# Top-eight search and match-replace pass over the run index row in the vector engine's constant setup

A Trainium2 kernel in raw Bass, reviewed for correctness before it was run.

## The reference

~~~python
import numpy as np
import jax
import jax.numpy as jnp
def _softmax(x, axis=-1):
    return jax.nn.softmax(x, axis=axis)
def _gelu(x):
    return jax.nn.gelu(x, approximate=True)
def _silu(x):
    return jax.nn.silu(x)
def _sigmoid(x):
    return jax.nn.sigmoid(x)
def _layernorm(x, axis=-1, eps=1e-05):
    m = jnp.mean(x, axis=axis, keepdims=True)
    v = jnp.var(x, axis=axis, keepdims=True)
    return (x - m) / jnp.sqrt(v + eps)
def _scatter_add(tgt, idx, src, axis=0):
    return tgt.at[idx].add(src)
def _segment_sum(src, seg, n):
    return jax.ops.segment_sum(src, seg, n)
kernel_name = 'mk_gnn_preln_d2_gnn_r8_08af9c'
def setup_inputs(seed: int=0):
    np.random.seed(seed)
    _w = jnp.asarray
    def _rec_inputs():
        import jax
        import jax.numpy as jnp
        _gk = jax.random.key(seed)
        x = -0.000202 + 1 * jax.random.normal(jax.random.fold_in(_gk, 1), (12500, 64), jnp.float32)
        _s = jax.random.randint(jax.random.fold_in(_gk, 2), (200000,), 0, 12500, jnp.int32)
        _d = jax.random.randint(jax.random.fold_in(_gk, 3), (200000,), 0, 12500, jnp.int32)
        _loop = jnp.arange(12500, dtype=jnp.int32)
        src = jnp.concatenate([_s, _d, _loop])
        dst = jnp.concatenate([_d, _s, _loop])
        _o = jnp.argsort(dst, stable=True)
        src = src[_o]
        dst = dst[_o]
        return (x, src, dst)
    x, src, dst = _rec_inputs()
    def _L0_gnn_setup():
        import jax, jax.numpy as jnp
        import numpy as np
        N_SRC = 12500
        N_EDGES = 125000
        IN_FEATS = 64
        N_CLASSES = 64
        key = jax.random.key(seed)
        k1, k2, k3, k4, k5 = jax.random.split(key, 5)
        x = jax.random.normal(k1, (N_SRC, IN_FEATS), dtype=jnp.float32)
        W_self = jax.random.normal(k2, (IN_FEATS, N_CLASSES), dtype=jnp.float32) / np.sqrt(IN_FEATS)
        W_neigh = jax.random.normal(k3, (IN_FEATS, N_CLASSES), dtype=jnp.float32) / np.sqrt(IN_FEATS)
        b = jnp.zeros((N_CLASSES,), dtype=jnp.float32)
        src = jax.random.randint(k4, (N_EDGES,), 0, N_SRC, dtype=jnp.int32)
        dst = jax.random.randint(k5, (N_EDGES,), 0, N_SRC, dtype=jnp.int32)
        return {'x': x, 'W_self': W_self, 'W_neigh': W_neigh, 'b': b, 'src': src, 'dst': dst, 'num_dst': N_SRC}
    _L0_gnn_all = _L0_gnn_setup()
    _L0_gnn_in = {k: v for k, v in _L0_gnn_all.items() if k in ('W_self', 'W_neigh', 'b')}
    del _L0_gnn_all
    def _L1_gnn_setup():
        import jax, jax.numpy as jnp
        import numpy as np
        N_NODES = 12500
        N_EDGES = 125000
        D = 64
        H = 128
        key = jax.random.key(seed)
        ks = jax.random.split(key, 12)
        x = jax.random.normal(ks[0], (N_NODES, D), dtype=jnp.float32)
        start = jax.random.randint(ks[1], (N_EDGES,), 0, N_NODES)
        end = jax.random.randint(ks[2], (N_EDGES,), 0, N_NODES)
        def w(k, fan_in, shape):
            return jax.random.normal(k, shape, dtype=jnp.float32) / jnp.sqrt(jnp.float32(fan_in))
        We1 = w(ks[3], 2 * D, (2 * D, H))
        be1 = jnp.zeros((H,), jnp.float32)
        We2 = w(ks[4], H, (H, 1))
        be2 = jnp.zeros((1,), jnp.float32)
        Wn1 = w(ks[5], 3 * D, (3 * D, H))
        bn1 = jnp.zeros((H,), jnp.float32)
        Wn2 = w(ks[6], H, (H, D))
        bn2 = jnp.zeros((D,), jnp.float32)
        return {'x': x, 'start': start, 'end': end, 'We1': We1, 'be1': be1, 'We2': We2, 'be2': be2, 'Wn1': Wn1, 'bn1': bn1, 'Wn2': Wn2, 'bn2': bn2}
    _L1_gnn_all = _L1_gnn_setup()
    _L1_gnn_in = {k: v for k, v in _L1_gnn_all.items() if k in ('We1', 'be1', 'We2', 'be2', 'Wn1', 'bn1', 'Wn2', 'bn2')}
    del _L1_gnn_all
    return {'x': x, 'src': src, 'dst': dst, 'L0_gnn_W_self': _L0_gnn_in['W_self'], 'L0_gnn_W_neigh': _L0_gnn_in['W_neigh'], 'L0_gnn_b': _L0_gnn_in['b'], 'L1_gnn_We1': _L1_gnn_in['We1'], 'L1_gnn_be1': _L1_gnn_in['be1'], 'L1_gnn_We2': _L1_gnn_in['We2'], 'L1_gnn_be2': _L1_gnn_in['be2'], 'L1_gnn_Wn1': _L1_gnn_in['Wn1'], 'L1_gnn_bn1': _L1_gnn_in['bn1'], 'L1_gnn_Wn2': _L1_gnn_in['Wn2'], 'L1_gnn_bn2': _L1_gnn_in['bn2']}
def reference(x, src, dst, L0_gnn_W_self, L0_gnn_W_neigh, L0_gnn_b, L1_gnn_We1, L1_gnn_be1, L1_gnn_We2, L1_gnn_be2, L1_gnn_Wn1, L1_gnn_bn1, L1_gnn_Wn2, L1_gnn_bn2):
    import jax
    import jax.numpy as jnp
    def _L0_gnn_ref(x, W_self, W_neigh, b, src, dst, num_dst):
        import jax, jax.numpy as jnp
        import numpy as np
        N_SRC = 12500
        N_EDGES = 125000
        IN_FEATS = 64
        N_CLASSES = 64
        msgs = x[src]
        summed = jax.ops.segment_sum(msgs, dst, num_segments=num_dst)
        deg = jax.ops.segment_sum(jnp.ones((src.shape[0],), x.dtype), dst, num_segments=num_dst)
        h_neigh = summed / jnp.maximum(deg, 1.0)[:, None]
        h_dst = x[:num_dst]
        h = h_dst @ W_self + h_neigh @ W_neigh + b
        return jax.nn.relu(h)
    def _L1_gnn_ref(x, start, end, We1, be1, We2, be2, Wn1, bn1, Wn2, bn2):
        import jax, jax.numpy as jnp
        import numpy as np
        N_NODES = 12500
        N_EDGES = 125000
        D = 64
        H = 128
        n = x.shape[0]
        xs = x[start]
        edge_inputs = jnp.concatenate([xs, x[end]], axis=1)
        h = jax.nn.relu(edge_inputs @ We1 + be1)
        e = jax.nn.sigmoid(h @ We2 + be2)
        m = e * xs
        m_sum = jax.ops.segment_sum(m, end, num_segments=n)
        m_max = jax.ops.segment_max(m, end, num_segments=n)
        m_max = jnp.where(jnp.isneginf(m_max), jnp.float32(0.0), m_max)
        messages = jnp.concatenate([m_max, m_sum], axis=-1)
        node_inputs = jnp.concatenate([messages, x], axis=1)
        h2 = jax.nn.relu(node_inputs @ Wn1 + bn1)
        x_out = h2 @ Wn2 + bn2 + x
        return x_out
    h = jnp.maximum(_layernorm(x, axis=-1), 0.0)
    x = x + _L0_gnn_ref(h, L0_gnn_W_self, L0_gnn_W_neigh, L0_gnn_b, src, dst, 12500)
    h = jnp.maximum(_layernorm(x, axis=-1), 0.0)
    x = x + _L1_gnn_ref(h, src, dst, L1_gnn_We1, L1_gnn_be1, L1_gnn_We2, L1_gnn_be2, L1_gnn_Wn1, L1_gnn_bn1, L1_gnn_Wn2, L1_gnn_bn2)
    return x
_drawn_inputs = setup_inputs
def setup_inputs(seed=0):
    import zlib
    import numpy as np
    out = dict(_drawn_inputs(seed))
    spreads = {'L0_gnn_b': (0.0, 0.1),
     'L1_gnn_be1': (0.0, 0.1),
     'L1_gnn_bn1': (0.0, 0.415),
     'L1_gnn_bn2': (0.0, 0.1)}
    factors = {}
    for name, (base, spread) in spreads.items():
        noise = np.random.default_rng([zlib.crc32(name.encode()), seed]).standard_normal(out[name].shape)
        drawn = base * np.exp(spread * noise) if base else spread * noise
        out[name] = jnp.asarray(drawn.astype(out[name].dtype))
    for name, factor in factors.items():
        out[name] = (out[name] * factor).astype(out[name].dtype)
    return out
~~~

## The kernel before

This version passed the check below.

Parts that the change does not touch are left out, as marked.

~~~python
from contextlib import ExitStack
import concourse.bass as bass
from concourse import mybir
F32 = mybir.dt.float32
BF16 = mybir.dt.bfloat16
I32 = mybir.dt.int32
ALU = mybir.AluOpType
ACT = mybir.ActivationFunctionType
AX = mybir.AxisListType
P = 128
EPS = 1e-5
SLOTS = 4
STAGES = 2
STAGE_COLS = 16
GROUP_COLS = STAGES * STAGE_COLS
PLACES = GROUP_COLS // SLOTS
STAGE_CHUNKS = STAGE_COLS // SLOTS
RUN = 64
BINS = 64
PARTS = 5
PCOLS = 2
REC = 4
PIECES = 3
PAIRS = P // 2
SUBS = 4
SUB_PAIRS = PAIRS // SUBS
BANK_PAIRS = 4
PAIR_GROUPS = PAIRS // BANK_PAIRS
BANK = 512
FAR = 128.0
XSEMS = 16
# ... lines 32 to 49 left out
def gnn_kernel(nc, x, src, dst, w_self, w_neigh, b0, we1, be1, we2, be2, wn1, bn1, wn2, bn2, out):
    N, D = x.shape
    E = src.shape[0]
    H = we1.shape[1]
    T = -(-N // P)
    NP = T * P
    ZROW = NP
    NROWS = NP + 1
    FULL = N // T
    REST = N - FULL * T
    ROW = max(r for r in range(1, T * D // (PARTS * PCOLS) + 1) if E % r == 0)
    TOP = E // ROW
    PASS = PARTS * PCOLS
    SITER = -(-(T + 1) // PASS)
    SCOLS = SITER * PASS
    THALF = 7
    TITER = T // (2 * THALF)
    FIRST = 4 * THALF
    assert TITER * 2 * THALF == T and T <= P and THALF * (SLOTS + 1) >= GROUP_COLS
    SRC_ROWS = -(-(E + RUN) // RUN)
    SRC_PAD = SRC_ROWS * RUN - E
    MAXCOLS = E + T * (SLOTS + 1)
    MAXCHUNKS = MAXCOLS // SLOTS + T
    MAXBLOCKS = E // RUN + T + 1
    STREAM = (MAXCOLS // RUN + 3 + THALF) * RUN
    def dram(name, shape, dt):
        return nc.dram_tensor(name, shape, dt).ap()
# ... lines 77 to 80 left out
    WORDS = 2 * D + REC
    records = dram("records", (NP, WORDS), F32)
    stream = dram("stream", (P, STREAM), I32)
    WROW = D + H
    OWN = H + 2 * D
    own_rows = dram("own_rows", (P, T * OWN), F32)
    hA_table = dram("hA_table", (NROWS, WROW), F32)
    with ExitStack() as ctx:
        def sb(name, shape, dt=F32):
            return ctx.enter_context(nc.sbuf_tensor(name, shape, dt))
        def psum(name, shape):
            return ctx.enter_context(nc.psum_tensor(name, shape, F32))
        def sem(name):
            return ctx.enter_context(nc.semaphore(name))
# ... lines 95 to 123 left out
        HOT_LO, HOT_HI = 2 * SUB_PAIRS * P, 2 * SUB_PAIRS * 2 * T
# ... lines 125 to 149 left out
        sstage = sb("sstage", [P, PARTS, PCOLS], I32)
        cols = sb("cols", [P, T])
        cols2 = sb("cols2", [P, T])
        cols3 = sb("cols3", [P, T])
# ... lines 154 to 162 left out
        iota_bin = sb("iota_bin", [P, BINS])
        iota_run = sb("iota_run", [P, RUN])
        iota_i = sb("iota_i", [P, RUN], I32)
        q_i = sb("q_i", [P, SCOLS], I32)
        bin_tot = sb("bin_tot", [P, BINS])
# ... lines 168 to 339 left out
        TAB_DMAS = 16 * 2
        X_DMAS = 16 * (2 if REST else 1)
        W_DMAS = 16 * 14
# ... lines 343 to 345 left out
        def _(pool):
            pool.iota(q_i[:, :], pattern=[[1, SCOLS]], base=0, channel_multiplier=T).then_inc(s_const, 1)
            pool.iota(iota_i[:, :], pattern=[[1, RUN]], base=0, channel_multiplier=0).then_inc(s_const, 1)
            pool.iota(tile_i[:, :], pattern=[[0, 1]], base=1, channel_multiplier=P).then_inc(s_const, 1)
            pool.iota(iota_p[:, :], pattern=[[1, P]], base=0, channel_multiplier=0).then_inc(s_const, 1)
# ... lines 351 to 376 left out
                    for k in range(THALF):
                        gather(runs[:, h, k, :], src_pad[:, :], tstage[:, h, k, 1:2], axis=1).then_inc(s_land[h], 16)
            pool.wait_ge(s_ctl, 4)
            with pool.If(highest_degree(pool) > RUN):
                with pool.Fori(0, T) as i:
                    n, before = tile_blocks(pool, i)
                    with pool.Fori(0, n) as b:
                        wait_alone(pool, s_blk, before + b + 1)
                        gather(runs[:, 0, 0, :], src_pad[:, :], tstage[:, 0, 0, 1:2], axis=1).then_inc(s_blkl, 16)
            def gather_layer(ly, table, places, ready, ready_at):
                pool.wait_ge(ready, ready_at)
                with pool.Fori(0, groups(pool)) as g:
                    for h in range(STAGES):
                        wait_alone(pool, ly.staged[h], 16 * (g + 1))
                        for c in range(STAGE_CHUNKS * h, STAGE_CHUNKS * (h + 1)):
                            wait_alone(pool, ly.used, g * GROUP_COLS + (c + 1) * SLOTS)
                            for s in range(SLOTS):
                                col = (c * SLOTS + s) % STAGE_COLS
                                gather(places[:, c * SLOTS + s, :], table[:, :],
                                       stage[:, h, col:col + 1]).then_inc(ly.got[c], 16)
            pool.wait_ge(s_h0w, H0_DMAS)
            with pool.If(highest_degree(pool) > RUN):
                with pool.Fori(0, T) as i:
                    n, before = tile_more(pool, i)
                    with pool.Fori(0, n) as b:
                        wait_alone(pool, s_xidx, before + b + 2)
                        for k in range(RUN):
                            gather(ring0[:, k, :], h0_table[:, :], xidx[:, k:k + 1]).then_inc(s_xgot[k % XSEMS], 16)
            with pool.Fori(0, T // 2) as j:
                for c in range(2):
                    wait_alone(pool, s_abs, j * 4 + (2 * c + 2))
                    pool.indirect_dma_start(
                        hA_table[:, :], bass.IndirectOffsetOnAxis(ap=node_id[:, c, 0:1], axis=0),
                        node[:, c, H + D:H + D + WROW], None).then_inc(s_hAw[c], 16)
            for c in range(2):
                pool.wait_ge(s_hAw[c], 16 * (T // 2))
            gather_layer(l1, hA_table, ring1, s_row, 16)
            with pool.Fori(0, TITER) as it:
                for h in range(2):
                    wait_alone(pool, s_outs, 4 * it + 2 * h + 2)
                    for k in range(THALF):
                        pool.indirect_dma_start(
                            out[:, :], bass.IndirectOffsetOnAxis(ap=out_idx[:, h, k, 0:1], axis=0),
                            out_rows[:, h, k, :], None, bounds_check=N - 1,
                            oob_is_err=False).then_inc(s_outw[h], 16)
            for h in range(2):
                pool.wait_ge(s_outw[h], 16 * THALF * TITER)
        @block.sync
        def _(sp):
            with nc.allow_non_contiguous_dma(reason="every ROW-th entry of the sorted list"):
                sp.dma_start(dst_top[:], dst_rows[:, 0:1].rearrange("a b -> (a b)")).then_inc(s_topd, 16)
            sp.wait_ge(s_topd, 16)
            sp.dma_start(top_i[:, :], dst_top[:].unsqueeze(0).to_broadcast([P, TOP])).then_inc(s_top, 16)
            sp.wait_ge(s_zero, 2)
            sp.dma_start(x_nodes[0:FULL], x[0:FULL * T, :].rearrange("(p t) d -> p t d", p=FULL)).then_inc(s_x, 16)
            if REST:
                sp.dma_start(x_nodes[FULL:FULL + 1, 0:REST], x[FULL * T:N, :].unsqueeze(0)).then_inc(s_x, 16)
            flat_src = src_pad.rearrange("a b -> (a b)")
            sp.dma_start(flat_src[0:E], src[:]).then_inc(s_tab, 16)
            sp.dma_start(flat_src[E:E + SRC_PAD].unsqueeze(0), src_tail[0:1, :]).then_inc(s_tab, 16)
            for h in range(2):
                sp.wait_ge(s_recw[h], 16 * THALF * TITER)
            ranks = records.rearrange("(p t) w -> p t w", p=P)
            sp.dma_start(ranked_f[:, 0:FIRST, :], ranks[:, 0:FIRST, 2 * D:WORDS]).then_inc(s_rank[0], 16)
            sp.wait_ge(s_rank[0], 16)
            sp.dma_start(ranked_f[:, FIRST:T, :], ranks[:, FIRST:T, 2 * D:WORDS]).then_inc(s_rank[1], 16)
            sp.wait_ge(s_ctl, 4)
            sp.sem_inc(s_rfree, 2)
            def write_tiles(it, h):
                _, before = tile_slots(sp, it * (2 * THALF) + h * THALF)
                wait_alone(sp, s_mask, it * (2 * THALF) + (h + 1) * THALF)
                sp.dma_start(stream[:, bass.ds(before, THALF * RUN)], runs_m[:, h, :]).then_inc(s_wr, 16)
                wait_alone(sp, s_wr, it * 32 + 16 * (h + 1))
                sp.sem_inc(s_rfree, 1)
            with sp.Fori(0, TITER - 1) as it:
                for h in range(2):
                    write_tiles(it, h)
            for h in range(2):
                write_tiles(TITER - 1, h)
            with sp.If(highest_degree(sp) > RUN):
                with sp.Fori(0, T) as i:
                    n, before = tile_blocks(sp, i)
                    _, slots_before = tile_slots(sp, i)
                    with sp.Fori(0, n) as b:
                        wait_alone(sp, s_blkm, before + b + 1)
                        col = nc.s_assert_within(slots_before + b * RUN, 0, STREAM - RUN,
                                                 skip_runtime_bounds_check_because="a tile's blocks start before its end")
                        sp.dma_start(stream[:, bass.ds(col, RUN)], runs_m[:, 0, 0:RUN]).then_inc(s_blkw, 16)
                        wait_alone(sp, s_blkw, (before + b + 1) * 16)
            slots = sp.value_load(tot[0:1, 0:1], min_val=T, max_val=MAXCOLS)
            sp.dma_start(stream[:, bass.ds(slots, RUN)], zcols[:, :]).then_inc(s_wr, 16)
            sp.wait_ge(s_wr, 16 * (T // THALF + 1))
            def relay_layer(ly, mirror):
                n = groups(sp)
                with sp.Fori(0, n) as g:
                    for h in range(STAGES):
                        for c in range(STAGE_CHUNKS * h, STAGE_CHUNKS * (h + 1)):
                            sp.wait_ge(ly.got[c], 16 * SLOTS * (g + 1))
                            if mirror and c == 0:
                                sp.dma_start(ring1[:, GROUP_COLS:GROUP_COLS + SLOTS - 1, :],
                                             ring1[:, 0:SLOTS - 1, :]).then_inc(s_mirror, 16)
                                sp.wait_ge(s_mirror, 16 * (g + 1))
                            sp.sem_inc(ly.landed, SLOTS)
                        next_cols = bass.ds(g * GROUP_COLS + GROUP_COLS + h * STAGE_COLS, STAGE_COLS)
                        sp.dma_start(stage[:, h, :], stream[:, next_cols]).then_inc(ly.staged[h], 16)
                for h in range(STAGES):
                    wait_alone(sp, ly.staged[h], 16 * (n + 1))
            with sp.If(highest_degree(sp) > RUN):
                with sp.Fori(0, T) as i:
                    n, before = tile_more(sp, i)
                    _, slots_before = tile_slots(sp, i)
                    with sp.Fori(0, n) as b:
                        wait_alone(sp, s_xidx, before + b + 1)
                        col = nc.s_assert_within(slots_before + (b * RUN + RUN), 0, STREAM - RUN,
                                                 skip_runtime_bounds_check_because="a tile's blocks start before its end")
                        sp.dma_start(xwin[:, :], stream[:, bass.ds(col, RUN)]).then_inc(s_xwin, 16)
            def load_edges(t, c):
                _, before = tile_slots(sp, t)
                sp.dma_start(win[:, c, :], stream[:, bass.ds(before, RUN)]).then_inc(s_win[c], 16)
            def load_nodes(t, c):
                sp.dma_start(xh[:, c, :], records_by_tile[:, bass.ds(t, 1), 0:2 * D].rearrange("p a w -> p (a w)")
                             ).then_inc(s_xh[c], 16)
            records_by_tile = records.rearrange("(p t) w -> p t w", p=P)
            for t in range(2):
                load_edges(t, t)
            for t in range(2):
                load_nodes(t, t)
            sp.wait_ge(s_prep, 2)
            for t in range(2, 4):
                load_edges(t, t & 1)
            with sp.Fori(2, T // 2) as q:
                wait_alone(sp, s_prep, q * 2)
                for c in range(2):
                    load_edges(q * 2 + c, c)
                for c in range(2):
                    wait_alone(sp, s_x1, q * 2 + (c - 3))
                    load_nodes(q * 2 + (c - 2), c)
            for c in range(2):
                sp.wait_ge(s_x1, T + c - 3)
                load_nodes(T - 2 + c, c)
            for h in range(STAGES):
                sp.dma_start(stage[:, h, :], stream[:, h * STAGE_COLS:(h + 1) * STAGE_COLS]).then_inc(l1.staged[h], 16)
            relay_layer(l1, True)
        @block.vector
        def _(v):
            st = Steps(v, s_dve, wait_alone)
            def bc(t, n):
                return t.unsqueeze(2).to_broadcast([t.shape[0], t.shape[1], n])
            def bc_mid(t, n):
                return t.unsqueeze(1).to_broadcast([t.shape[0], n, t.shape[1]])
            v.memset(ones[:, :], 1.0).then_inc(s_zero, 1)
            st.done(v.memset(zeros[:, :], 0.0))
            st.done(v.memset(one1[:, :], 1.0))
            st.done(v.memset(src_tail[:, :], 0))
            st.done(v.memset(runs_m[:, :, :], ZROW))
            st.done(v.memset(zcols[:, :], ZROW))
            st.done(v.memset(eps_col[:, :], EPS))
            st.done(v.memset(rec[:, :, :], 0))
            st.done(v.memset(iota_hi2[:, :, :, :], -1.0))
            st.done(v.memset(hT[D:D + 1, :], 1.0))
            st.link(v.memset(x_nodes[96:P], 0.0))
            v.memset(stats[:, :], 0.0).then_inc(s_zero, 1)
            v.wait_ge(s_const, 7)
            st.link(v.tensor_copy(q_node[:, :], q_i[:, :]))
            v.tensor_scalar(q_mid[:, :], q_node[:, :], -0.5, None, ALU.add).then_inc(s_q, 1)
            v.wait_ge(s_top, 16)
            v.tensor_copy(top[:, :], top_i[:, :]).then_inc(s_q, 1)
            st.done(v.tensor_copy(iota_bin[:, :], iota_i[:, 0:BINS]))
            st.done(v.tensor_copy(ident_b[:, :], ident[:, :]))
            st.done(v.tensor_copy(iota_lo2[:, :, :], bc(iota_p[:, :], 2)))
            for h in range(2):
                half = slice(h * (P // 2), (h + 1) * (P // 2))
                st.done(v.tensor_copy(iota_hi2[half, h, :, :], bc(iota_p[half, 0:T], 2)))
            st.done(v.tensor_copy(iota_run[:, :], iota_i[:, :]))
            st.done(v.tensor_copy(tile_rank[:, :], tile_i[:, :]))
            def rows_of(at, after):
                v.wait_ge(s_bal, after)
                st.link(v.tensor_scalar(row[:, at], balance[:, at], 0.5, TOP / 2 - 1, ALU.mult, ALU.add))
                st.link_alone(v.tensor_scalar(row[:, at], row[:, at], 0.0, None, ALU.max))
            def stage_rows(at, a):
                v.tensor_copy(sstage[:, a, :], row[:, at]).then_inc(s_idx, 1)
            def count(it, a):
                v.wait_ge(s_got[a], 16 * PCOLS * (it + 1))
                for k in range(PCOLS):
                    col = bass.ds(it * PASS + a * PCOLS + k, 1)
                    ins = v.tensor_scalar(below_out[:, k, :], got[:, a, k, :], q_node[:, col], 0.0, ALU.is_lt, ALU.add,
                                          accum_out=below[:, col])
                st.link_alone(ins)
            for a in range(PARTS):
                rows_of(slice(a * PCOLS, (a + 1) * PCOLS), (a + 1) * PCOLS)
                stage_rows(slice(a * PCOLS, (a + 1) * PCOLS), a)
            first, per = st.now(), 2 + PARTS
            with v.Fori(0, SITER - 1) as it:
                st.at(it * per + first)
                rows_of(bass.ds(it * PASS + PASS, PASS), it * PASS + 2 * PASS)
                for a in range(PARTS):
                    count(it, a)
                    stage_rows(bass.ds(it * PASS + PASS + a * PCOLS, PCOLS), a)
                assert st.n == per
            st.at(first + per * (SITER - 1))
            for a in range(PARTS):
                count(SITER - 1, a)
            st.link(v.scalar_tensor_tensor(out=start[:, :], in0=row[:, :], scalar=float(ROW), in1=below[:, :],
                                           op0=ALU.mult, op1=ALU.add))
            st.done(v.tensor_copy(rec[:, :, 0], q_i[:, 0:T]))
            st.done(v.tensor_copy(rec[:, :, 1], start[:, 0:T]))
            st.link(v.tensor_tensor(cols[:, :], start[:, 1:T + 1], start[:, 0:T], ALU.subtract))
            st.done(v.tensor_copy(rec[:, :, 2], cols[:, :]))
            st.link(v.tensor_scalar(bins[:, :], cols[:, :], float(BINS - 1), -1.0, ALU.min, ALU.mult))
            st.link(v.tensor_scalar(bins[:, :], bins[:, :], float(BINS - 1), None, ALU.add))
            st.link(v.tensor_tensor(onehot, bc(iota_bin[:, :], T), bc_mid(bins[:, :], BINS), ALU.is_equal))
            st.link(v.tensor_tensor_scan(order_flat, ones[:, 0:1].to_broadcast([P, BINS * T]), onehot_flat, 0.0,
                                         ALU.mult, ALU.add))
            st.done(v.memset(bin_before[:, 0:1], 0.0))
            st.link(v.tensor_copy(bin_before[:, 1:BINS], order[:, 0:BINS - 1, T - 1]))
            v.tensor_tensor(bin_tot[:, :], order[:, :, T - 1], bin_before[:, :], ALU.subtract).then_inc(s_bins, 1)
            st.link(v.tensor_reduce(top_deg[:, :], cols[:, :], AX.X, ALU.max))
            v.wait_ge(s_binp, 1)
            st.link(v.tensor_copy(bin_tot[:, :], ps_t[:, 0:BINS]))
            st.link(v.tensor_tensor_scan(bin_scan[:, :], ones[:, 0:BINS], bin_tot[:, :], 0.0, ALU.mult, ALU.add))
            v.tensor_scalar(below_out[:, 0, 0:BINS], bin_scan[:, :], tile_rank[:, 0:1], 0.0, ALU.is_lt, ALU.add,
                            accum_out=classes[:, 0:1]).then_inc(s_degf, 1)
            st.link(v.tensor_tensor(bin_scan[:, :], bin_scan[:, :], bin_tot[:, :], ALU.subtract))
            st.link(v.tensor_tensor(bin_off[:, :], bin_scan[:, :], ps_u[:, 0:BINS], ALU.add))
            st.link(v.tensor_tensor(bin_off[:, :], bin_off[:, :], bin_before[:, :], ALU.subtract))
            def rank_nodes(lo, hi):
                at = slice(lo, hi)
                st.link(v.scalar_tensor_tensor(out=order[:, :, at], in0=order[:, :, at], scalar=-1.0,
                                               in1=bc(bin_off[:, :], hi - lo), op0=ALU.add, op1=ALU.add))
                st.link(v.tensor_tensor(order[:, :, at], order[:, :, at], onehot[:, :, at], ALU.mult))
                st.link(v.tensor_reduce(cols2[:, at], order[:, :, at].rearrange("p b t -> p t b"), AX.X, ALU.add))
                st.link(v.tensor_copy(icols[:, at], cols2[:, at]))
                st.done(v.tensor_single_scalar(icols2[:, at], icols[:, at], P - 1, ALU.bitwise_and))
                st.link(v.tensor_single_scalar(icols[:, at], icols[:, at], P.bit_length() - 1, ALU.logical_shift_right))
                st.done(v.tensor_copy(cols2[:, at], icols2[:, at]))
                st.link(v.tensor_copy(cols3[:, at], icols[:, at]))
                st.link(v.scalar_tensor_tensor(out=cols[:, at], in0=cols2[:, at], scalar=float(T), in1=cols3[:, at],
                                               op0=ALU.mult, op1=ALU.add))
                st.link(v.tensor_copy(rec[:, at, 4], cols[:, at]))
            def stage_record(tiles_at, h):
                v.tensor_copy(rank_rec[:, h, :, 0:D], x_nodes[:, tiles_at, :]).then_inc(s_rec, 1)
                v.tensor_copy(rank_rec[:, h, :, D:2 * D], h_nodes[:, tiles_at, :]).then_inc(s_rec, 1)
                v.tensor_copy(rank_rec[:, h, :, 2 * D:].bitcast(I32), rec[:, tiles_at, :]).then_inc(s_rec, 1)
            def layer_norm_relu(rows, to, scratch, n, count):
                st.link(v.tensor_reduce(cols[:, 0:n], rows, AX.X, ALU.add))
                st.link(v.tensor_scalar(cols[:, 0:n], cols[:, 0:n], 1.0 / D, None, ALU.mult))
                st.link(v.tensor_tensor(to, rows, bc(cols[:, 0:n], D), ALU.subtract))
                st.link(v.tensor_tensor(scratch, to, to, ALU.mult))
                v.tensor_reduce(cols2[:, 0:n], scratch, AX.X, ALU.add).then_inc(s_var, 1)
                v.wait_ge(s_std, count)
                st.link(v.reciprocal(cols3[:, 0:n], cols3[:, 0:n]))
                st.link(v.tensor_tensor(to, to, bc(cols3[:, 0:n], D), ALU.mult))
                return v.tensor_scalar(to, to, 0.0, None, ALU.max)
            def first_h(tiles_at, count):
                layer_norm_relu(x_nodes[:, tiles_at, :], h_nodes[:, tiles_at, :], norm_scratch[:, :, :], THALF, count
                                ).then_inc(s_h0, 1)
                v.wait_ge(s_h0, count)
                first, second, third = (pieces[:, tiles_at, k * D:(k + 1) * D] for k in range(PIECES))
                st.link(v.tensor_copy(first, h_nodes[:, tiles_at, :]))
                st.link(v.tensor_tensor(rest_1[:, :, :], h_nodes[:, tiles_at, :], first, ALU.subtract))
                st.link(v.tensor_copy(second, rest_1[:, :, :]))
                st.link(v.tensor_tensor(third, rest_1[:, :, :], second, ALU.subtract))
            rank_nodes(0, 2 * THALF)
            v.wait_ge(s_x, X_DMAS)
            for h in range(2):
                first_h(slice(h * THALF, (h + 1) * THALF), h + 1)
                stage_record(slice(h * THALF, (h + 1) * THALF), h)
            rank_nodes(2 * THALF, T)
            first, per = st.now(), 10 * 2
            with v.Fori(0, TITER - 1) as it:
                st.at(it * per + first)
                for h in range(2):
                    tiles_at = bass.ds(it * (2 * THALF) + (2 + h) * THALF, THALF)
                    first_h(tiles_at, it * 2 + h + 3)
                    wait_alone(v, s_recw[h], 16 * THALF * (it + 1))
                    stage_record(tiles_at, h)
                assert st.n == per, st.n
            st.at(first + per * (TITER - 1))
            st.link(v.memset(extra_f[:, :], 0.0))
            v.wait_ge(s_mxr, 1)
            st.link(v.tensor_reduce(over[:, :], ps_h[0:1, P:2 * P], AX.X, ALU.max))
            st.link(v.tensor_copy(tot[:, 2:3], over[:, :]))
            st.link(v.tensor_scalar(over[:, :], over[:, :], float(1 - BINS), 0.0, ALU.add, ALU.max))
            st.link(v.tensor_scalar(crow[:, 1, :], ps_h[0:1, 0:T], 0.0, None, ALU.is_equal))
            st.link(v.tensor_tensor(crow[:, 1, :], crow[:, 1, :], over[:, :].to_broadcast([1, T]), ALU.mult))
            st.link(v.tensor_scalar(crow[:, 0, :], ps_h[0:1, 0:T], -1.0, float(BINS - 1), ALU.mult, ALU.add))
            st.link(v.tensor_tensor(crow[:, 0, :], crow[:, 0, :], crow[:, 1, :], ALU.add))
            def word_sums(value, at):
                st.link(v.tensor_copy(ctl[:, :, at], value))
                st.link(v.tensor_tensor_scan(crow[:, 3, :], one1[:, :], value, 0.0, ALU.mult, ALU.add))
                if at == 0:
                    st.link(v.tensor_copy(tot[:, 0:1], crow[:, 3, T - 1:T]))
                    st.link(v.tensor_scalar(cols[0:1, 1:2], crow[:, 3, T - 1:T], float(GROUP_COLS - 1), None, ALU.add))
                    st.link(v.tensor_copy(tot[:, 3:4], cols[0:1, 1:2]))
                    st.link(v.tensor_single_scalar(tot[:, 1:2], tot[:, 3:4], GROUP_COLS.bit_length() - 1,
                                                   ALU.logical_shift_right))
                st.link(v.tensor_tensor(crow[:, 3, :], crow[:, 3, :], value, ALU.subtract))
                st.link(v.tensor_copy(ctl[:, :, at + 1], crow[:, 3, :]))
            def rounded_up(value, unit, to, at_least):
                st.link(v.tensor_scalar(crow[:, 3, :], value, float(unit - 1), None, ALU.add))
                st.link(v.tensor_copy(irow[:, 0, :], crow[:, 3, :]))
                st.link(v.tensor_single_scalar(irow[:, 1, :], irow[:, 0, :], unit.bit_length() - 1,
                                               ALU.logical_shift_right))
                st.link(v.tensor_copy(to, irow[:, 1, :]))
                st.link(v.tensor_scalar(to, to, float(at_least), None, ALU.max))
            st.link(v.tensor_scalar(crow[:, 1, :], crow[:, 0, :], float(SLOTS + 1), None, ALU.max))
            word_sums(crow[:, 1, :], 0)
            halves = crow[:, 3, :].rearrange("p (h t) -> p h t", t=THALF)
            st.link(v.tensor_tensor(crow[:, 2, :].rearrange("p (h t) -> p h t", t=THALF), halves,
                                    halves[:, :, 0:1].to_broadcast([1, T // THALF, THALF]), ALU.subtract))
            st.link(v.tensor_tensor(crow[:, 2, :], crow[:, 2, :], merge_max[:, :], ALU.min))
            st.link(v.tensor_copy(ctl[:, :, 4], crow[:, 2, :]))
            rounded_up(crow[:, 0, :], RUN, crow[:, 2, :], 1)
            word_sums(crow[:, 2, :], 2)
            st.link(v.tensor_scalar(crow[:, 2, :], crow[:, 2, :], -1.0, 1.0, ALU.add, ALU.max))
            word_sums(crow[:, 2, :], 8)
            rounded_up(crow[:, 1, :], SLOTS, crow[:, 2, :], 2)
            word_sums(crow[:, 2, :], 5)
            st.link(v.tensor_copy(crow[:, 0, :], ctl[:, :, 1]))
            st.link(v.tensor_tensor(crow[:, 0, :], crow[:, 0, :], crow[:, 1, :], ALU.add))
            st.link(v.tensor_scalar(crow[:, 2, :], crow[:, 2, :], float(-SLOTS), float(SLOTS), ALU.mult, ALU.add))
            st.link(v.tensor_tensor(crow[:, 0, :], crow[:, 0, :], crow[:, 2, :], ALU.add))
            st.link(v.tensor_copy(ctl[:, :, 7], crow[:, 0, :]))
            v.memset(top_deg[:, :], 0.0).then_inc(s_ctl, 4)
            v.wait_ge(s_ctl, 4)
            def stage_tiles(tiles_at, h):
                v.tensor_copy(tstage[:, h, :, :], ranked[:, tiles_at, 0:2]).then_inc(s_tidx, 1)
            v.wait_ge(s_rank[0], 16)
            for h in range(2):
                stage_tiles(slice(h * THALF, (h + 1) * THALF), h)
            st.link(v.tensor_copy(deg[:, 0:FIRST], ranked[:, 0:FIRST, 2]))
            def mask(got, to, rest, steps, scratch):
                steps.link(v.tensor_tensor(scratch[0], scratch[1], rest, ALU.is_lt))
                steps.link(v.scalar_tensor_tensor(out=scratch[0], in0=got, scalar=float(-ZROW), in1=scratch[0],
                                                  op0=ALU.add, op1=ALU.mult))
                return v.tensor_scalar(to, scratch[0], float(ZROW), None, ALU.add)
            def take_tiles(it, h):
                wait_alone(v, s_land[h], 16 * THALF * (it + 1))
                wait_alone(v, s_rfree, 2 * it + h + 1)
                first_tile = it * (2 * THALF) + h * THALF
                st.link(v.tensor_tensor(valid[:, :, :], bc_mid(iota_run[:, :], THALF),
                                        bc(deg[:, bass.ds(first_tile, THALF)], RUN), ALU.is_lt))
                st.link_alone(v.scalar_tensor_tensor(out=valid[:, :, :], in0=runs[:, h, :, :], scalar=float(-ZROW),
                                                     in1=valid[:, :, :], op0=ALU.add, op1=ALU.mult))
                for k in range(THALF):
                    at = tile_word(v, first_tile + k, 4, 0, (THALF - 1) * RUN)
                    v.tensor_scalar(runs_m[:, h, bass.ds(at, RUN)], valid[:, k, :], float(ZROW), None,
                                    ALU.add).then_inc(s_mask, 1)
                    wait_alone(v, s_mask, first_tile + k + 1)
            for h in range(2):
                take_tiles(0, h)
                stage_tiles(slice((2 + h) * THALF, (3 + h) * THALF), h)
            v.wait_ge(s_rank[1], 16)
            st.link(v.tensor_copy(deg[:, FIRST:T], ranked[:, FIRST:T, 2]))
            st.link(v.tensor_scalar(rdeg[:, :], deg[:, :], 1.0, None, ALU.max))
            st.link(v.reciprocal(rdeg[:, :], rdeg[:, :]))
            first, per = st.now(), 2 * 2
# ... lines 734 to 744 left out
            with v.If(highest_degree(v) > RUN):
                wait_alone(v, s_wr, 16 * (T // THALF))
                with v.Fori(0, T) as i:
# ... lines 748 to 751 left out
                    with v.Fori(0, n) as b:
# ... lines 753 to 756 left out
                        mask(runs[:, 0, 0, :], runs_m[:, 0, 0:RUN], left.to_broadcast([P, RUN]), gen,
                             (valid[:, 0, :], iota_run[:, :])).then_inc(s_blkm, 1)
                        gen.done(v.tensor_scalar(offset, offset, float(RUN), None, ALU.add))
                        gen.link(v.tensor_scalar(left, left, float(-RUN), None, ALU.add))
# ... lines 761 to 765 left out
            with v.If(highest_degree(v) > RUN):
                with v.Fori(0, T) as i:
# ... lines 768 to 770 left out
                    with v.Fori(0, n) as b:
# ... lines 772 to 774 left out
                        mask(xwin[:, :], xidx[:, :], left.to_broadcast([P, RUN]), more,
                             (valid[:, 0, :], iota_run[:, :])).then_inc(s_xidx, 1)
                        for k in range(XSEMS):
                            wait_alone(v, s_xgot[k], e * (16 * RUN // XSEMS))
# ... lines 779 to 785 left out
            def edge_ids(q):
                for c in range(2):
                    v.wait_ge(s_win[c], q * 16 + 16)
                ids = win[:, :, :].rearrange("p c k -> p (c k)")
                st.done(v.tensor_tensor(past[:, :, :], bc_mid(iota_run[:, :], 2),
                                        bc(deg[:, bass.ds(q * 2, 2)], RUN), ALU.is_ge))
                st.link_alone(v.tensor_scalar(quot[:, :], ids, 1.0 / T, 0.25 / T, ALU.mult, ALU.add))
# ... lines 793 to 827 left out
            def new_x(q, c):
# ... lines 829 to 831 left out
                v.scalar_tensor_tensor(out=node[:, c, H:H + D], in0=ps_y[:, 0:D], scalar=0.0, in1=xh[:, c, 0:D],
                                       op0=ALU.max, op1=ALU.add).then_inc(s_x1, 1)
                wait_alone(v, s_x1, q * 2 + (c + 1))
                st.link_alone(v.bn_stats(stats[:, :], node[:, c, H:H + D]))
                v.bn_aggr(mv[:, :], stats[:, :]).then_inc(s_var1, 1)
            def new_h(q, c):
# ... lines 838 to 841 left out
                if not isinstance(q, int) or q:
                    wait_alone(v, s_hAw[c], q * 16)
                v.tensor_scalar(node[:, c, H + D:H + 2 * D], normed[:, :], 0.0, None, ALU.max).then_inc(s_h1, 1)
                v.tensor_copy(node_id[:, c, :], at_tile(ranked, q * 2 + c, 0, 1)).then_inc(s_h1, 1)
            def phase(q, c, new=True, ids=True, mean=True, last=True):
# ... lines 847 to 892 left out
            def weigh(w):
                v.wait_ge(s_pre, w + 1)
                v.scalar_tensor_tensor(out=act_w[:, :, :], in0=pre[:, :, :], scalar=0.0,
                                       in1=bc_mid(we2_rows[:, :], SLOTS), op0=ALU.max, op1=ALU.mult).then_inc(s_act, 1)
            def score(w):
                v.wait_ge(s_act, w + 1)
# ... lines 899 to 904 left out
            def chunk_maximum(w):
                v.wait_ge(s_msg, w + 1)
                v.wait_ge(s_acc, w + 1)
                v.tensor_reduce(chunk_max[:, :], msg[:, :, :].rearrange("p s d -> p d s"), AX.X,
                                ALU.max).then_inc(s_cmax, 1)
            def maximum(w):
                v.wait_ge(s_cmax, w + 1)
                v.tensor_tensor(cat[:, 0:D], cat[:, 0:D], chunk_max[:, :], ALU.max).then_inc(s_acc, 1)
            def finish(i):
                v.wait_ge(l1.y, i + 1)
# ... lines 915 to 1230 left out
_INS = ['x', 'src', 'dst', 'L0_gnn_W_self', 'L0_gnn_W_neigh', 'L0_gnn_b', 'L1_gnn_We1', 'L1_gnn_be1', 'L1_gnn_We2',
        'L1_gnn_be2', 'L1_gnn_Wn1', 'L1_gnn_bn1', 'L1_gnn_Wn2', 'L1_gnn_bn2']
def kernel(**inputs):
# ... lines 1234 to 1239 left out
    for name in _INS:
        a = _np.ascontiguousarray(inputs[name])
        arrays[f"in_{name}_dram"] = a
        args.append(nc.dram_tensor(f"in_{name}_dram", a.shape, _mybir.dt.from_np(a.dtype), kind="ExternalInput").ap())
    args.append(nc.dram_tensor("out_dram", inputs['x'].shape, _mybir.dt.float32, kind="ExternalOutput").ap())
# ... lines 1245 to 1248 left out
~~~

## The change

During constant setup, the vector engine runs a top-eight search over `iota_run` into the first eight columns of `cols`. It then replaces those eight values in place with `match_replace` and rebuilds `iota_run` from `iota_i`. `cols` serves as scratch because its real contents are computed later. Each new instruction is chained through the `Steps` counter, so the row is back to 0..63 before any mask uses it.

~~~diff
--- before.py
+++ after.py
@@ -548,8 +548,11 @@
                 half = slice(h * (P // 2), (h + 1) * (P // 2))
                 st.done(v.tensor_copy(iota_hi2[half, h, :, :], bc(iota_p[half, 0:T], 2)))
             st.done(v.tensor_copy(iota_run[:, :], iota_i[:, :]))
             st.done(v.tensor_copy(tile_rank[:, :], tile_i[:, :]))
+            st.link(v.max(out=cols[:, 0:8], in_=iota_run[:, :]))
+            st.link(v.match_replace(out=iota_run[:, :], in_to_replace=cols[:, 0:8], in_values=iota_run[:, :], imm_value=0.0))
+            st.link(v.tensor_copy(iota_run[:, :], iota_i[:, :]))
             def rows_of(at, after):
                 v.wait_ge(s_bal, after)
                 st.link(v.tensor_scalar(row[:, at], balance[:, at], 0.5, TOP / 2 - 1, ALU.mult, ALU.add))
                 st.link_alone(v.tensor_scalar(row[:, at], row[:, at], 0.0, None, ALU.max))
~~~

## The check

The check is the build for the chip, then a run in the instruction-level simulator with its race detector on. The run must end, and the outputs must be finite and agree with the reference within bounds. The ways it can end:

A. it passes
B. a data race: two accesses to the same memory (SBUF, PSUM or DRAM) that nothing orders, a PSUM bank conflict among them
C. a semaphore race: a wait that different increments can meet, or an increment or clear that is not ordered with a wait and can change what the wait sees
D. deadlock or hang: instructions wait on each other for ever, whether the build finds the cycle, the simulator stops, or the run times out
E. NaN or inf turns up in an output or on the way
F. wrong values: finite, but they differ from the reference by more than the check allows
G. a read of memory that was never written or still holds another tile's data, or an access out of bounds
H. the build refuses the kernel: no space, an operand or instruction that the hardware rules do not allow, or a check of the builder such as low-precision accumulation
I. the chip stops the program with an error

## The review, before the run

**Scope.** Three vector instructions are added after the setup copies. They touch `iota_run`, `cols[:, 0:8]`, `iota_i` and the `Steps` semaphore `s_dve`.

**What `done` and `link` mean.** The `Steps` class is not in the shown lines, so its meaning comes from use.
- Both count one step. `per = 2 + PARTS` matches two calls in `rows_of` plus one per `count`. `per = 10 * 2` matches ten calls in `first_h`.
- Wherever the next instruction reads the result, the code uses `link`, for example `st.link(v.tensor_copy(q_node[:, :], q_i[:, :]))` before `q_mid`.
- `done` marks results needed only after some later `link`: the startup memsets, `bin_before[:, 0:1]` just before a linked copy, and `icols2` before the linked shift.
- So `done` increments without waiting, and `link` increments and then waits.

**`iota_run`, first write to first read (least trusted).** The order after the change is:
1. `st.done(v.tensor_copy(iota_run[:, :], iota_i[:, :]))`
2. `st.done(v.tensor_copy(tile_rank[:, :], tile_i[:, :]))`
3. `st.link(v.max(out=cols[:, 0:8], in_=iota_run[:, :]))`

If step 1 takes the counter to n, step 2 takes it to n+1 and the wait for n+2 comes only after `max`. No wait lies between the write of `iota_run` and its read. The last self-wait on `s_dve` before it follows the `q_node` copy, several instructions earlier. `v.wait_ge(s_top, 16)` concerns a DMA and also precedes the copy.

Before the change this `done` was harmless. The first visible reader of `iota_run` is the `valid` comparison in `take_tiles`, many links later. The new `max` brings the first reader to two instructions after the writer.

The Trainium skill's VectorE page says the drain between operations does not make a same-engine read-after-write safe. It also says one intervening vector operation removed the stale read on silicon, and the `tile_rank` copy is one. The values would therefore probably be right. A detector that asks for a semaphore edge still finds none. No read-after-write in the shown code of the earlier version lacks such an edge, so nothing suggests the detector accepts one.

**`max` to `match_replace`.** `cols[:, 0:8]` is written under `link`, so the wait precedes the read. The read of `iota_run` by `max` also completes before the in-place write. Safe.

**`match_replace` to the restoring copy.** Both are linked, so the double write is ordered and later masks see the rebuilt row. `iota_i` is covered by `v.wait_ge(s_const, 7)`. Safe.

**`cols` as scratch.** It is [P, 98] fp32, so eight columns fit. `st.link(v.tensor_tensor(cols[:, :], start[:, 1:T + 1], ...))` rewrites all of it before a real use. No other engine is seen using it this early. Safe.

**Counts.** Three increments are added on `s_dve`. The loop bases come from `first = st.now()`, taken afterwards, and the per-trip counts do not change. `s_idx`, `s_q`, `s_zero` and the others are untouched. No wait becomes unreachable, and no hang is seen.

**Operands and build.** All inputs and outputs of the two new operations are fp32 in SBUF over 128 partitions. The row has 64 elements and the result 8. PSUM is not involved. In-place `match_replace` reads and writes the same pattern. No rule on the operands is visibly broken.

**Numerics.** The row holds distinct values 0..63. The top eight, 63 to 56, become 0, and the copy then restores the row. Nothing non-finite appears and the final values do not change.

**Remaining doubt.** The detector might accept program order on one engine, or count the intervening copy as enough; the version would then pass. The consistent use of `link` before every dependent vector read argues against that.

Chances: A 24, B 65, C 2, D 1, E 1, F 2, G 1, H 3, I 1.

Forecast: B

## The result

The version failed with a data race.

~~~text
RaceCondition: Single-core race (core 0)
READ(iota_run) without proper synchronization with prior op WRITE(iota_run) which is DVE instruction #21, but this READ is only synchronized with DVE instructions through #13.
Prior Instruction I-1467 : DVE TensorCopy out=[dt.float32@iota_run_set:[[64, 128], [1, 64]]] in=[dt.int32@iota_i_set:[[64, 128], [1, 64]]]  update:S[s_dve]++1
Current Instruction I-1469 : DVE Max out=[dt.float32@cols_set:[[98, 128], [1, 8]]] in=[dt.float32@iota_run_set:[[64, 128], [1, 64]]]  update:S[s_dve]++1
~~~

## The repair

A later version passed the same check. Against the failing version:

~~~diff
--- before.py
+++ after.py
@@ -542,19 +542,19 @@
             v.wait_ge(s_top, 16)
             v.tensor_copy(top[:, :], top_i[:, :]).then_inc(s_q, 1)
             st.done(v.tensor_copy(iota_bin[:, :], iota_i[:, 0:BINS]))
             st.done(v.tensor_copy(ident_b[:, :], ident[:, :]))
             st.done(v.tensor_copy(iota_lo2[:, :, :], bc(iota_p[:, :], 2)))
             for h in range(2):
                 half = slice(h * (P // 2), (h + 1) * (P // 2))
                 st.done(v.tensor_copy(iota_hi2[half, h, :, :], bc(iota_p[half, 0:T], 2)))
             st.done(v.tensor_copy(iota_run[:, :], iota_i[:, :]))
-            st.done(v.tensor_copy(tile_rank[:, :], tile_i[:, :]))
+            st.link(v.tensor_copy(tile_rank[:, :], tile_i[:, :]))
             st.link(v.max(out=cols[:, 0:8], in_=iota_run[:, :]))
             st.link(v.match_replace(out=iota_run[:, :], in_to_replace=cols[:, 0:8], in_values=iota_run[:, :], imm_value=0.0))
             st.link(v.tensor_copy(iota_run[:, :], iota_i[:, :]))
             def rows_of(at, after):
                 v.wait_ge(s_bal, after)
                 st.link(v.tensor_scalar(row[:, at], balance[:, at], 0.5, TOP / 2 - 1, ALU.mult, ALU.add))
                 st.link_alone(v.tensor_scalar(row[:, at], row[:, at], 0.0, None, ALU.max))
             def stage_rows(at, a):
                 v.tensor_copy(sstage[:, a, :], row[:, at]).then_inc(s_idx, 1)
~~~

## Why

**The fault.** The change places a reader of `iota_run` two vector instructions after its writer, with no wait between them:

- `st.done(v.tensor_copy(iota_run[:, :], iota_i[:, :]))`
- `st.done(v.tensor_copy(tile_rank[:, :], tile_i[:, :]))`
- `st.link(v.max(out=cols[:, 0:8], in_=iota_run[:, :]))`

Both `done` calls increment `s_dve`, but neither makes the vector engine wait. The `link` on `v.max` waits only after that instruction has been issued. That wait protects `match_replace`, not the read made by `max` itself. The body of `Steps` is left out above; its use throughout the kernel and the tool's numbers agree with this reading.

**How the message comes about.** Count the vector instructions from the top of the block, leaving out waits:

- #1 is the memset of `ones`. #2 to #11 are the memsets from `zeros` to `x_nodes`, the last under `link`. #12 is the memset of `stats`.
- #13 is `st.link(v.tensor_copy(q_node[:, :], q_i[:, :]))`.
- #14 and #15 are `q_mid` and `top`, which increment `s_q`.
- #16 to #18 are `iota_bin`, `ident_b` and `iota_lo2`. #19 and #20 are the two trips of the `iota_hi2` loop.
- #21 is the `iota_run` copy, #22 the `tile_rank` copy and #23 `max`.

The tool calls the write "DVE instruction #21" and says the read is "only synchronized with DVE instructions through #13". So #13, the `q_node` copy, is the last instruction before `max` that the vector engine had waited on. In `s_dve` counts, the ten steps at #2 to #11 and the `q_node` copy make 11. The `iota_run` copy brings the counter to 17 and the `tile_rank` copy to 18. The engine had waited only for 11 when `max` read the row.

The wait on `s_top` in between covers the DMA into `top_i`, so it does not order #21.

The earlier version passed with the same `done`, because many linked steps separate the copy from its first visible reader, the `valid` comparison in `take_tiles`. The fault is a writer left on `done` when its first reader moved close.

**The repair.** One word changes: the `tile_rank` copy goes from `st.done` to `st.link`. The vector engine now waits for that copy's step, 18 in the count above, before it issues `max`. That value includes the increment made by the `iota_run` copy at step 17, so the wait covers the write.

This cures the missing order; it does not only silence the check, since a real semaphore wait now stands between write and read. `tile_rank` plays no part in the race. Its copy is simply the last step before `max`.

The three added instructions are the same in the failing and the repaired version. Their own `link` calls were already enough for the later pairs: `cols` from `max` to `match_replace`, and `iota_run` from `match_replace` to the restoring copy.

**Not settled.** Putting `link` on the `iota_run` copy itself should order the pair just as well; not run. The failing run reports only this race, but the repaired version passed the whole check.

## On a chip

Probably no harm to the output: the only visible consumer of what `max` writes is `match_replace`, whose result the linked copy from `iota_i` overwrites, and `cols` is rewritten in full from `start` before real use (this rests on the code shown). The Trainium skill's page "VectorE: DVE Perf Modes" says a same-engine read-after-write without a semaphore was measured stale on trn2 between two consecutive operations, and that one intervening vector operation removed it; the `tile_rank` copy is such an operation, but this exact case was not run on a chip.

## The review in hindsight

The review forecast B and named the right pair. The deciding step was "the wait for n+2 comes only after `max`": it asked when the wait of a `link` takes effect, and did not treat the `link` on `max` as cover for the read of `max`. It also named the last earlier wait correctly, the one after the `q_node` copy, which is the tool's #13.

It left that distance as "several instructions earlier" and the counter as n. Counting the block gives writer #21, reader #23 and last synchronized #13, the first and last of which the tool prints. The count would have made the claim exact, but it would not have changed the forecast.

The 24 given to a pass rested on the detector perhaps accepting program order or one intervening copy. The run shows that it accepts neither: the `tile_rank` copy stood between write and read and the race was still reported.

## What to carry to other kernels

When a new instruction reads a buffer set up earlier on the same engine, check that a wait or an explicit drain before the read covers the writer, for example a wait whose value includes the writer's increment. A wait attached after the new reader protects only what follows it. On the vector engine, program order and an unrelated operation in between do not satisfy the race detector, even where the skill's measurement suggests the chip would read the right bytes. A write left without a wait because its readers were far away must be looked at again when a reader moves close.
